# A small Pool-engine memset placed among the indirect gathers of the message-gathering loop, with its own scratch tile

A Trainium2 kernel in raw Bass, reviewed for correctness before it was run.

## The reference

~~~python
import numpy as np
import jax
import jax.numpy as jnp
def _softmax(x, axis=-1):
    return jax.nn.softmax(x, axis=axis)
def _gelu(x):
    return jax.nn.gelu(x, approximate=True)
def _silu(x):
    return jax.nn.silu(x)
def _sigmoid(x):
    return jax.nn.sigmoid(x)
def _layernorm(x, axis=-1, eps=1e-05):
    m = jnp.mean(x, axis=axis, keepdims=True)
    v = jnp.var(x, axis=axis, keepdims=True)
    return (x - m) / jnp.sqrt(v + eps)
def _scatter_add(tgt, idx, src, axis=0):
    return tgt.at[idx].add(src)
def _segment_sum(src, seg, n):
    return jax.ops.segment_sum(src, seg, n)
kernel_name = 'mk_gps_d1_gnn_r8_4bd44c'
def setup_inputs(seed: int=0):
    np.random.seed(seed)
    _w = jnp.asarray
    def _rec_inputs():
        import jax
        import jax.numpy as jnp
        _gk = jax.random.key(seed)
        x = -0.0003713 + 1 * jax.random.normal(jax.random.fold_in(_gk, 1), (6250, 256), jnp.float32)
        _s = jax.random.randint(jax.random.fold_in(_gk, 2), (100000,), 0, 6250, jnp.int32)
        _d = jax.random.randint(jax.random.fold_in(_gk, 3), (100000,), 0, 6250, jnp.int32)
        _loop = jnp.arange(6250, dtype=jnp.int32)
        src = jnp.concatenate([_s, _d, _loop])
        dst = jnp.concatenate([_d, _s, _loop])
        _o = jnp.argsort(dst, stable=True)
        src = src[_o]
        dst = dst[_o]
        edge_type_16 = jax.random.randint(jax.random.fold_in(_gk, 12), (206250,), 0, 16, jnp.int32)
        return (x, src, dst, edge_type_16)
    x, src, dst, edge_type_16 = _rec_inputs()
    def _L0_gnn_setup():
        import jax, jax.numpy as jnp
        import numpy as np
        NUM_NODES = 6250
        NUM_RELATIONS = 16
        HIDDEN_DIM = 256
        NUM_EDGES = 100000
        key = jax.random.key(seed)
        k_x, k_ei, k_et, k_wr, k_ws, k_b = jax.random.split(key, 6)
        x = jax.random.normal(k_x, (NUM_NODES, HIDDEN_DIM), dtype=jnp.float32)
        edge_index = jax.random.randint(k_ei, (2, NUM_EDGES), 0, NUM_NODES, dtype=jnp.int64)
        edge_type = jax.random.randint(k_et, (NUM_EDGES,), 0, NUM_RELATIONS, dtype=jnp.int64)
        lim = float(np.sqrt(6.0 / (HIDDEN_DIM + HIDDEN_DIM)))
        W_rel = jax.random.uniform(k_wr, (NUM_RELATIONS, HIDDEN_DIM, HIDDEN_DIM), minval=-lim, maxval=lim, dtype=jnp.float32)
        W_self = jax.random.uniform(k_ws, (HIDDEN_DIM, HIDDEN_DIM), minval=-lim, maxval=lim, dtype=jnp.float32)
        bias = jnp.zeros((HIDDEN_DIM,), dtype=jnp.float32)
        return {'x': x, 'edge_index': edge_index, 'edge_type': edge_type, 'W_rel': W_rel, 'W_self': W_self, 'bias': bias}
    _L0_gnn_all = _L0_gnn_setup()
    _L0_gnn_in = {k: v for k, v in _L0_gnn_all.items() if k in ('W_rel', 'W_self', 'bias')}
    del _L0_gnn_all
    def _L0_mix_setup():
        import math
        import jax, jax.numpy as jnp
        import numpy as np
        EPS_DIV = 1e-07
        EPS_NORM = 1e-12
        def _l2_normalize(x, axis):
            n = jnp.sqrt(jnp.sum(x * x, axis=axis, keepdims=True))
            return x / jnp.maximum(n, EPS_NORM)
        key = jax.random.key(seed)
        ks = jax.random.split(key, 5)
        b, N, C = (8, 512, 256)
        x = jax.random.normal(ks[0], (b, N, C), dtype=jnp.float32)
        W_qkv = jax.random.normal(ks[1], (C, 3 * C), dtype=jnp.float32) * (1.0 / math.sqrt(C))
        b_qkv = jax.random.normal(ks[2], (3 * C,), dtype=jnp.float32) * 0.02
        W_out = jax.random.normal(ks[3], (C, C), dtype=jnp.float32) * (1.0 / math.sqrt(C))
        b_out = jax.random.normal(ks[4], (C,), dtype=jnp.float32) * 0.02
        return {'x': x, 'W_qkv': W_qkv, 'b_qkv': b_qkv, 'W_out': W_out, 'b_out': b_out}
    _L0_mix_all = _L0_mix_setup()
    _L0_mix_in = {k: v for k, v in _L0_mix_all.items() if k in ('W_qkv', 'b_qkv', 'W_out', 'b_out')}
    del _L0_mix_all
    def _L0_ffn_setup():
        import jax, jax.numpy as jnp
        import numpy as np
        B, A = (512, 8)
        IN, OUT = (256, 256)
        SH1, SH2 = (256, 128)
        EH1, EH2 = (128, 64)
        E, TOPK = (4, 2)
        def _shared_mlp(x, W1, b1, W2, b2, W3, b3):
            h = jax.nn.relu(x @ W1 + b1)
            h = jax.nn.relu(h @ W2 + b2)
            return h @ W3 + b3
        def _experts_mlp(x, eW1, eb1, eW2, eb2, eW3, eb3):
            h = jax.nn.relu(jnp.einsum('baf,efh->ebah', x, eW1) + eb1[:, None, None, :])
            h = jax.nn.relu(jnp.einsum('ebah,ehg->ebag', h, eW2) + eb2[:, None, None, :])
            o = jnp.einsum('ebag,ego->ebao', h, eW3) + eb3[:, None, None, :]
            return jnp.moveaxis(o, 0, -1)
        key = jax.random.key(seed)
        ks = jax.random.split(key, 16)
        s = 0.05
        return {'x': jax.random.normal(ks[0], (B, A, IN), jnp.float32), 'sW1': jax.random.normal(ks[1], (IN, SH1), jnp.float32) * s, 'sb1': jnp.zeros((SH1,), jnp.float32), 'sW2': jax.random.normal(ks[2], (SH1, SH2), jnp.float32) * s, 'sb2': jnp.zeros((SH2,), jnp.float32), 'sW3': jax.random.normal(ks[3], (SH2, OUT), jnp.float32) * s, 'sb3': jnp.zeros((OUT,), jnp.float32), 'eW1': jax.random.normal(ks[4], (E, IN, EH1), jnp.float32) * s, 'eb1': jnp.zeros((E, EH1), jnp.float32), 'eW2': jax.random.normal(ks[5], (E, EH1, EH2), jnp.float32) * s, 'eb2': jnp.zeros((E, EH2), jnp.float32), 'eW3': jax.random.normal(ks[6], (E, EH2, OUT), jnp.float32) * s, 'eb3': jnp.zeros((E, OUT), jnp.float32), 'gW': jax.random.normal(ks[7], (IN, E), jnp.float32) * s, 'gb': jnp.zeros((E,), jnp.float32)}
    _L0_ffn_all = _L0_ffn_setup()
    _L0_ffn_in = {k: v for k, v in _L0_ffn_all.items() if k in ('sW1', 'sb1', 'sW2', 'sb2', 'sW3', 'sb3', 'eW1', 'eb1', 'eW2', 'eb2', 'eW3', 'eb3', 'gW', 'gb')}
    del _L0_ffn_all
    return {'x': x, 'src': src, 'dst': dst, 'edge_type_16': edge_type_16, 'L0_gnn_W_rel': _L0_gnn_in['W_rel'], 'L0_gnn_W_self': _L0_gnn_in['W_self'], 'L0_gnn_bias': _L0_gnn_in['bias'], 'L0_mix_W_qkv': _L0_mix_in['W_qkv'], 'L0_mix_b_qkv': _L0_mix_in['b_qkv'], 'L0_mix_W_out': _L0_mix_in['W_out'], 'L0_mix_b_out': _L0_mix_in['b_out'], 'L0_ffn_sW1': _L0_ffn_in['sW1'], 'L0_ffn_sb1': _L0_ffn_in['sb1'], 'L0_ffn_sW2': _L0_ffn_in['sW2'], 'L0_ffn_sb2': _L0_ffn_in['sb2'], 'L0_ffn_sW3': _L0_ffn_in['sW3'], 'L0_ffn_sb3': _L0_ffn_in['sb3'], 'L0_ffn_eW1': _L0_ffn_in['eW1'], 'L0_ffn_eb1': _L0_ffn_in['eb1'], 'L0_ffn_eW2': _L0_ffn_in['eW2'], 'L0_ffn_eb2': _L0_ffn_in['eb2'], 'L0_ffn_eW3': _L0_ffn_in['eW3'], 'L0_ffn_eb3': _L0_ffn_in['eb3'], 'L0_ffn_gW': _L0_ffn_in['gW'], 'L0_ffn_gb': _L0_ffn_in['gb']}
def reference(x, src, dst, edge_type_16, L0_gnn_W_rel, L0_gnn_W_self, L0_gnn_bias, L0_mix_W_qkv, L0_mix_b_qkv, L0_mix_W_out, L0_mix_b_out, L0_ffn_sW1, L0_ffn_sb1, L0_ffn_sW2, L0_ffn_sb2, L0_ffn_sW3, L0_ffn_sb3, L0_ffn_eW1, L0_ffn_eb1, L0_ffn_eW2, L0_ffn_eb2, L0_ffn_eW3, L0_ffn_eb3, L0_ffn_gW, L0_ffn_gb):
    import jax
    import jax.numpy as jnp
    def _L0_gnn_ref(x, edge_index, edge_type, W_rel, W_self, bias):
        import jax, jax.numpy as jnp
        import numpy as np
        NUM_NODES = 6250
        NUM_RELATIONS = 16
        HIDDEN_DIM = 256
        NUM_EDGES = 100000
        xw = jnp.einsum('nd,rdh->nrh', x, W_rel)
        src = edge_index[0]
        dst = edge_index[1]
        messages = xw[src, edge_type]
        agg = jax.ops.segment_sum(messages, dst, num_segments=NUM_NODES)
        out = agg + x @ W_self + bias
        return jax.nn.relu(out)
    def _L0_mix_ref(x, W_qkv, b_qkv, W_out, b_out):
        import math
        import jax, jax.numpy as jnp
        import numpy as np
        EPS_DIV = 1e-07
        EPS_NORM = 1e-12
        def _l2_normalize(x, axis):
            n = jnp.sqrt(jnp.sum(x * x, axis=axis, keepdims=True))
            return x / jnp.maximum(n, EPS_NORM)
        b, N, C = x.shape
        qkv = x @ W_qkv + b_qkv
        q, k, v = jnp.split(qkv, 3, axis=2)
        q = q - jnp.mean(q, axis=2, keepdims=True)
        k = k - jnp.mean(k, axis=2, keepdims=True)
        q2 = q * q
        k2 = k * k
        q2s = jnp.sum(q2, axis=2, keepdims=True)
        k2s = jnp.sum(k2, axis=2, keepdims=True)
        k2 = _l2_normalize(k2 / (k2s + EPS_DIV), axis=-2)
        q2 = _l2_normalize(q2 / (q2s + EPS_DIV), axis=-1)
        kv = jnp.einsum('bnc,bnd->bcd', k2, v)
        t2 = jnp.einsum('bnc,bcd->bnd', q2, kv) / math.sqrt(N)
        attn = v + t2
        return attn @ W_out + b_out
    def _L0_ffn_ref(x, sW1, sb1, sW2, sb2, sW3, sb3, eW1, eb1, eW2, eb2, eW3, eb3, gW, gb):
        import jax, jax.numpy as jnp
        import numpy as np
        B, A = (512, 8)
        IN, OUT = (256, 256)
        SH1, SH2 = (256, 128)
        EH1, EH2 = (128, 64)
        E, TOPK = (4, 2)
        def _shared_mlp(x, W1, b1, W2, b2, W3, b3):
            h = jax.nn.relu(x @ W1 + b1)
            h = jax.nn.relu(h @ W2 + b2)
            return h @ W3 + b3
        def _experts_mlp(x, eW1, eb1, eW2, eb2, eW3, eb3):
            h = jax.nn.relu(jnp.einsum('baf,efh->ebah', x, eW1) + eb1[:, None, None, :])
            h = jax.nn.relu(jnp.einsum('ebah,ehg->ebag', h, eW2) + eb2[:, None, None, :])
            o = jnp.einsum('ebag,ego->ebao', h, eW3) + eb3[:, None, None, :]
            return jnp.moveaxis(o, 0, -1)
        all_out = _experts_mlp(x, eW1, eb1, eW2, eb2, eW3, eb3)
        shared = _shared_mlp(x, sW1, sb1, sW2, sb2, sW3, sb3)
        gates = jax.nn.softmax(x @ gW + gb, axis=-1)
        topv, topi = jax.lax.top_k(gates, TOPK)
        topw = jax.nn.softmax(topv, axis=-1)
        sel = jnp.take_along_axis(all_out, topi[:, :, None, :], axis=-1)
        gated = jnp.sum(sel * topw[:, :, None, :], axis=-1)
        return shared + gated
    edge_index = jnp.stack([src, dst])
    xn = _layernorm(x, axis=-1)
    x = x + _L0_gnn_ref(xn, edge_index, edge_type_16, L0_gnn_W_rel, L0_gnn_W_self, L0_gnn_bias) + _L0_mix_ref(xn[None], L0_mix_W_qkv, L0_mix_b_qkv, L0_mix_W_out, L0_mix_b_out)[0]
    x = x + _L0_ffn_ref(_layernorm(x, axis=-1)[None], L0_ffn_sW1, L0_ffn_sb1, L0_ffn_sW2, L0_ffn_sb2, L0_ffn_sW3, L0_ffn_sb3, L0_ffn_eW1, L0_ffn_eb1, L0_ffn_eW2, L0_ffn_eb2, L0_ffn_eW3, L0_ffn_eb3, L0_ffn_gW, L0_ffn_gb)[0]
    return x
_drawn_inputs = setup_inputs
def setup_inputs(seed=0):
    import zlib
    import numpy as np
    out = dict(_drawn_inputs(seed))
    spreads = {'L0_gnn_bias': (0.0, 0.491),
     'L0_ffn_sb1': (0.0, 2.0),
     'L0_ffn_sb2': (0.0, 0.8),
     'L0_ffn_sb3': (0.0, 0.367),
     'L0_ffn_eb1': (0.0, 0.8),
     'L0_ffn_eb2': (0.0, 0.8),
     'L0_ffn_eb3': (0.0, 0.516),
     'L0_ffn_gb': (0.0, 0.8)}
    factors = {'L0_mix_b_out': 8.0,
     'L0_ffn_eW1': 5.64,
     'L0_ffn_eW2': 4.906,
     'L0_ffn_eW3': 3.939,
     'L0_ffn_gW': 3.75,
     'L0_ffn_sW1': 3.101}
    for name, (base, spread) in spreads.items():
        noise = np.random.default_rng([zlib.crc32(name.encode()), seed]).standard_normal(out[name].shape)
        drawn = base * np.exp(spread * noise) if base else spread * noise
        out[name] = jnp.asarray(drawn.astype(out[name].dtype))
    for name, factor in factors.items():
        out[name] = (out[name] * factor).astype(out[name].dtype)
    return out
~~~

## The kernel before

This version passed the check below.

Parts that the change does not touch are left out, as marked.

~~~python
from contextlib import ExitStack
from math import ceil, floor, sqrt
import numpy as np
import concourse.bass as bass
from concourse import mybir
from concourse.alu_op_type import AluOpType as ALU
F32 = mybir.dt.float32
F16 = mybir.dt.float16
I32 = mybir.dt.int32
ACT = mybir.ActivationFunctionType
AX = mybir.AxisListType
P = 128
D = 256
H = D // P
R = 16
N = 6250
E = 206250
T = -(-N // P)
TAIL = N - (T - 1) * P
NP = T * P
GN = 64
GT = P // GN
NG = T * GT
PAIRS = GN * R
DEG = E / N
BLOCKS = 18
CAP = BLOCKS * P
TB = GT * BLOCKS
BANK_N = 32
ROWS, ROW = 125, E // 125
EPAD = E + CAP
PADDST = 8191
SCALE = 64.0
EPS_LN, EPS_DIV, EPS_NORM = 1e-5, 1e-7, 1e-12
Z = 4.3
CH = 7
NEB = -(-E // P)
RH = R // 4
REL_LOADS = H * R // RH
MS = 3
L1 = 1 + -(-(T - 1) // MS)
PS = 3
J2 = (T - L1) // 2
EX, EH1, EH2 = 4, 128, 64
BIAS = 4 * D + EX
POST_C = 16 + P * H + 1 + P
RB = 6
OH = 12
U_AT = 3
AHEAD = 8
MSLOT = TB // MS
PSLOT = 2 * TB // PS
PE_AT = ((0, 1, 3, 10, 12, 17), (0, 9, 10, 16, 18, 22), (0, 9, 10, 16, 18, 22))
ACT_AT = ((1, 2, 5, 5, 7, 8, 13), (2, 9, 11, 12, 13, 14, 19), (2, 9, 11, 12, 13, 14, 19))
DVE_AT = ((0, 2, 4, 6, 8, 10, 14, 18), (1, 4, 10, 11, 14, 16, 20, 23), (1, 4, 10, 11, 14, 16, 20, 23))
PE_AT_0 = ((5, 11, 13, 18, 20, 23),) + PE_AT[1:]
ACT_AT_0 = ((7, 11, 13, 13, 14, 15, 21),) + ACT_AT[1:]
DVE_AT_0 = ((6, 9, 13, 13, 15, 18, 22, 23),) + DVE_AT[1:]
def windows():
    out = []
    for b in range(BLOCKS):
        lo = floor(P * b / DEG - Z * sqrt((DEG - 1) * P * b / DEG) / DEG)
        hi = ceil(P * (b + 1) / DEG + Z * sqrt((DEG - 1) * P * (b + 1) / DEG) / DEG) + 1
        if b < 2 * (GN // 8):
            lo, hi = min(lo, 8 * (b // 2)), max(hi, 8 * (b // 2) + 8)
        out.append((max(lo, 0), min(hi, GN)))
    return out
WIN = windows()
W16_ACT_AT = (12, 14)
WMAX = max(hi - lo for lo, hi in WIN) * R
LAST0 = max(b for b, (lo, hi) in enumerate(WIN) if lo < BANK_N)
FIRST1 = min(b for b, (lo, hi) in enumerate(WIN) if hi > BANK_N)
def build(nc, x, src, dst, etype, w_rel, w_self, g_bias, w_qkv, b_qkv, w_out, b_out, s_w1, s_b1,
          s_w2, s_b2, s_w3, s_b3, e_w1, e_b1, e_w2, e_b2, e_w3, e_b3, g_w, g_b,
          c_ident, c_iota, c_group, c_post, c_pad, out):
    ctx = ExitStack()
    with ctx:
        def sb(name, shape, dt=F32):
            return ctx.enter_context(nc.sbuf_tensor(name, shape, dt))
        def sem(name):
            return ctx.enter_context(nc.semaphore(name))
        table = nc.dram_tensor("table", (NP, 2 * D), F16).ap()
        sums_t = nc.dram_tensor("sums_t", (2 * NG * PAIRS, 2 * D), F16).ap()
        sums_d = nc.dram_tensor("sums_d", (NG * PAIRS, D), F32).ap()
        xnt_d = nc.dram_tensor("xnt_d", (T, P, 2 * D), F16).ap()
        q2nt_d = nc.dram_tensor("q2nt_d", (T, P, D), F32).ap()
        u_d = nc.dram_tensor("u_d", (T, P, D), F32).ap()
        src_p = nc.dram_tensor("src_p", (EPAD,), I32).ap()
        dst_p = nc.dram_tensor("dst_p", (EPAD,), I32).ap()
        typ_p = nc.dram_tensor("typ_p", (EPAD,), I32).ap()
        ident = sb("ident", [P, P])
        iota16 = sb("iota16", [P, PAIRS], F16)
        group_c = sb("group_c", [P, 2 * BLOCKS + 1])
        post_c = sb("post_c", [P, POST_C])
        ones = sb("ones", [P, P])
        zeros = sb("zeros", [P, 512])
        eps_ln = sb("eps_ln", [P, 1])
        wr = sb("wr", [P, 3, H, R, D], F16)
        wown = sb("wown", [P, H, 2 * D])
        wvo = wown[:, :, 0:D]
        wkq16 = sb("wkq16", [P, 3, H, 2 * D], F16)
        wown16 = sb("wown16", [P, 3, H, 2 * D], F16)
        wkq = sb("wkq", [P, H, 2 * D])
        m1 = sb("m1", [P, H, D])
        sw1 = sb("sw1", [P, H, D])
        ew1 = sb("ew1", [P, H, EX, EH1])
        sw2 = sb("sw2", [P, H, P])
        ew2 = sb("ew2", [P, EX, EH2])
        sw3 = sb("sw3", [P, D])
        ew3 = sb("ew3", [P, H, D])
        gw = sb("gw", [P, H, EX])
        bias_row = sb("bias_row", [1, BIAS])
        bias_left = sb("bias_left", [1, BIAS])
        bias_part = sb("bias_part", [1, 3, BIAS], F16)
        bias16 = sb("bias16", [3, BIAS], F16)
        ones16 = sb("ones16", [3, P], F16)
        b3 = sb("b3", [EX + 1, D])
        b1_col = sb("b1_col", [P, H + EX])
        b2_col = sb("b2_col", [P, 1 + H])
        idx_t = sb("idx_t", [P, NG + GT, BLOCKS], I32)
        key_t = sb("key_t", [P, NG + GT, BLOCKS])
        hot_v = sb("hot_v", [P, BLOCKS])
        idx_now = sb("idx_now", [P, 2, TB], I32)
        key_now = sb("key_now", [P, TB])
        ring = sb("ring", [P, TB, 2 * D], F16)
        hot = sb("hot", [P, OH, WMAX], F16)
        s_hi = sb("s_hi", [P, H, R, P], F16)
        s_lo = sb("s_lo", [P, H, R, P], F16)
        xnt_g = sb("xnt_g", [P, 2, H, P], F16)
        x_g = sb("x_g", [P, D])
        u_g = sb("u_g", [P, D])
        work = sb("work", [P, 20, D])
        (xn_m, xnt_m, k2, k2n, k4, q2, q4, q2n, q2nt, k2n_sum, k4_sum) = (work[:, j, :] for j in range(11))
        xnt_m = xnt_m.bitcast(F16)
        xn_m = (xn_m, work[:, 13, :], work[:, 14, :])
        tab_m = work[:, 11, :].bitcast(F16)
        (u_p, q2nt_p, x1, xn2, xn2t, h2, h2g, o_p) = (work[:, j, :] for j in range(8))
        h1 = work[:, 12:15, :].rearrange("p a (b n) -> p (a b) n", n=P)
        h2s = work[:, 15, 0:P]
        stat = sb("stat", [P, 32])
        gate = sb("gate", [P, 96])
        w5t = sb("w5t", [EX + 1, P])
        ring_f = ring[:, :, :].rearrange("p a b -> p (a b)").bitcast(F32)
        s_f, s_f2 = (own[:, :, :, :].rearrange("p a b c -> p (a b c)").bitcast(F32) for own in (s_hi, s_lo))
        def chunk(flat, width):
            return flat.rearrange("p (a b) -> p a b", b=width)
        xc = (chunk(ring_f[:, 0:CH * D], D), chunk(s_f[:, 0:CH * D], D))
        xnc = (chunk(ring_f[:, CH * D:2 * CH * D], D), chunk(s_f2[:, 0:CH * D], D))
        tabc = (chunk(ring[:, :, :].rearrange("p a b -> p (a b)")[:, 4 * CH * D:6 * CH * D], 2 * D),
                chunk(work[:, 12:12 + CH, :].rearrange("p a b -> p (a b)").bitcast(F16), 2 * D))
        rows = ring_f[0:ROWS, 3 * CH * D:3 * CH * D + ROW].bitcast(I32)
        nxt = ring_f[0:ROWS, 3 * CH * D + ROW:3 * CH * D + 2 * ROW].bitcast(I32)
        wr_f = wr[:, :, :, :, :].rearrange("p a b c d -> p (a b c d)").bitcast(F32)
        src_g, dst_g, typ_g = (wr_f[0:NG, j * CAP:(j + 1) * CAP].bitcast(I32) for j in range(3))
        key_g, srcf_g = (wr_f[0:NG, j * CAP:(j + 1) * CAP] for j in (3, 4))
        wstage = (work[:, 12:12 + RH, :], work[:, 12 + RH:12 + 2 * RH, :])
        st = sb("st", [P, CH, 6])
        mv = sb("mv", [P, CH, 2])
        rstd = sb("rstd", [P, CH])
        ec = sb("ec", [P, 8])
        ei = sb("ei", [P, 2], I32)
        rfb = sb("rfb", [ROWS, NG])
        bad = sb("bad", [P, 4])
        wvt_s = work[:, 2:4, :]
        wo_s = work[:, 4:6, :]
        wq_s = work[:, 6:12, :].rearrange("p (h c) d -> p h (c d)", h=H)
        bv_col = sb("bv_col", [P, H])
        bvb = sb("bvb", [P, H, P])
        bvo_b = sb("bvo_b", [P, D])
        pcol = sb("pcol", [P, 8])
        carrier = sb("carrier", [P, 1])
        flag = sb("flag", [1, 1], I32)
        flag_f = sb("flag_f", [1, 1])
        gp_i = sb("gp_i", [P, 5], I32)
        gp_f = sb("gp_f", [P, 3])
        gp_rows = ring[:, 0, :]
        gp_was, gp_new = ring_f[:, D:2 * D], ring_f[:, 2 * D:3 * D]
        gp_same = ring[:, 3, 0:P]
        gp_earlier = ring_f[:, 4 * D:4 * D + P]
        gp_keys = ring_f[:, 4 * D + P:5 * D]
        gp_parts = ring[:, 6:8, :]
        gp_left = ring_f[:, 8 * D:9 * D]
        banks = [ctx.enter_context(nc.psum_tensor(f"bank{i}", [P, 512], F32)) for i in range(8)]
        GB = banks[4]
        B5, B6, B7 = banks[5:8]
        names = """search_in consts_in x_in0 x_in1 weights_in mixing_in bias_in rel_in0 rel_in1 pad_made edges_pad
            rows_in next_in ln_done sd_ready xn_ready hi_ready lo_ready tab_out0 tab_out1 rf_ready rf_wide
            row_ready row_got start_ready edges_got edges_kf srcf_ready turned turned_k turned_s prep_dve
            prep_act rel_lo mixw_pe idx_ready keys_ready hot_ready blocks_used hi_done lo_done w_done xg_in
            u_half u_ready u_out bias_parts batches bad_ready flag_sum flag_ready gp_clear gp_in0 gp_in1 gp_in2
            gp_key gp_wide gp_made gp_got gp_sum gp_new gp_out gp_row_in gp_row_made gp_row_out gp_done dve_g
            m_qtc m_q_out m_qt m_q2 m_q4 m_nb m_q2n m_sum m_in m_turned m_xnt m_xnt_out m_k m_k2 m_k2n m_k4
            m_used m_xn m_xh w16_ready w16_hi w16_lo mix_dve mix_act mix_pe p_in p_sd p_mix p_x1 p_ln p_xn2 p_xt
            p_xtc p_log p_h1s p_h1e p_h1 p_max p_exp p_gmax p_exp2 p_w5 p_wt p_wtc p_wb p_l2 p_h2 p_h2g p_l3
            p_out out_done dve_c dve_c2 dve_p dve_m""".split()
        s = {n: sem(n) for n in names}
        x_in, tab_out, rel_in = ([s[f"{n}{buf}"] for buf in range(2)] for n in ("x_in", "tab_out", "rel_in"))
        got = [sem(f"got{i}") for i in range(TB // RB)]
        block = ctx.enter_context(nc.Block())
        def chunk_rows(c):
            return slice(c * CH * P, (c + 1) * CH * P)
        NC_P = T // CH
        CHUNKS = (NC_P - NC_P // 2, NC_P // 2)
        assert NC_P == 7
        @block.sync
        def _(sp):
            sp.dma_start(rows, dst.rearrange("(r c) -> r c", c=ROW)).then_inc(s["rows_in"], 16)
            def ln_in(n, buf):
                c = 2 * n + buf
                own = xc[buf]
                if isinstance(c, int) and c == NC_P - 1:
                    sp.dma_start(own[:, 0:CH - 1, :], x[(NC_P - 1) * CH * P:(T - 1) * P, :]
                                 .rearrange("(j p) d -> p j d", p=P)).then_inc(x_in[buf], 16)
                    sp.wait_ge(s["pad_made"], 1)
                    sp.dma_start(own[0:TAIL, CH - 1, :], x[(T - 1) * P:N, :]).then_inc(x_in[buf], 16)
                else:
                    sp.dma_start(own, x[bass.ds(c * (CH * P), CH * P), :]
                                 .rearrange("(j p) d -> p j d", p=P)).then_inc(x_in[buf], 16)
            def ln_out(n, buf, fetch=True):
                c = 2 * n + buf
                if fetch:
                    sp.wait_ge(s["xn_ready"], c + 1)
                    ln_in(n + 1, buf)
                sp.wait_ge(s["lo_ready"], c + 1)
                sp.dma_start(table[bass.ds(c * (CH * P), CH * P), :].rearrange("(j p) d -> p j d", p=P),
                             tabc[buf]).then_inc(tab_out[buf], 16)
            ln_in(0, 0)
            sp.dma_start(group_c[:, :], c_group).then_inc(s["search_in"], 16)
            sp.dma_start(ident[:, :], c_ident).then_inc(s["search_in"], 16)
            ln_in(0, 1)
            for k, (full, own) in enumerate(((dst_p, dst), (src_p, src), (typ_p, etype))):
                sp.dma_start(full[0:E].rearrange("(r c) -> r c", c=ROW),
                             own.rearrange("(r c) -> r c", c=ROW)).then_inc(s["edges_pad"], 16)
                sp.dma_start(full[E:EPAD].rearrange("(r c) -> r c", c=P),
                             c_pad[k, :].rearrange("(r c) -> r c", c=P)).then_inc(s["edges_pad"], 16)
            sp.dma_start(iota16[:, :], c_iota).then_inc(s["consts_in"], 16)
            sp.dma_start(post_c[:, :], c_post).then_inc(s["consts_in"], 16)
            with sp.Fori(0, NC_P // 2 - 1) as k:
                ln_out(k, 0)
                ln_out(k, 1)
            def rel_load(k):
                h, r0 = k * RH // R, k * RH % R
                if k >= 2:
                    sp.wait_ge(s["rel_lo"], k - 1)
                sp.dma_start(wstage[k % 2], w_rel[r0:r0 + RH, h * P:(h + 1) * P, :].rearrange("r p c -> p r c"))\
                  .then_inc(rel_in[k % 2], 16)
            ln_out(NC_P // 2 - 1, 0)
            sp.dma_start(wq_s, w_qkv.rearrange("(h p) c -> p h c", p=P)).then_inc(s["mixing_in"], 16)
            sp.dma_start(wo_s, w_out.rearrange("(h p) c -> p h c", p=P)).then_inc(s["mixing_in"], 16)
            sp.dma_start(wown[:, :, D:2 * D], w_self.rearrange("(h p) c -> p h c", p=P))\
              .then_inc(s["mixing_in"], 16)
            ln_out(NC_P // 2 - 1, 1, fetch=False)
            ln_out(NC_P // 2, 0, fetch=False)
            sp.wait_ge(tab_out[1], CHUNKS[1] * 16)
            rel_load(0)
            rel_load(1)
            def m_load(m):
                if not isinstance(m, int) or m:
                    sp.wait_ge(s["m_xn"], m)
                sp.dma_start(tab_m, table[bass.ds(m * P, P), :]).then_inc(s["m_in"], 16)
            def m_store(m):
                sp.wait_ge(s["m_xnt"], m + 1)
                sp.dma_start(xnt_d[bass.ds(m, 1), :, :].rearrange("o p d -> (o p) d"), xnt_m)\
                  .then_inc(s["m_xnt_out"], 16)
            def m_store_q(m):
                sp.wait_ge(s["m_qtc"], m + 1)
                sp.dma_start(q2nt_d[bass.ds(m, 1), :, :].rearrange("o p d -> (o p) d"), q2nt)\
                  .then_inc(s["m_q_out"], 16)
            def g_load(t, m_now):
                sp.wait_ge(s["m_xnt_out"], m_now * 16)
                if not isinstance(t, int) or t:
                    sp.wait_ge(s["u_ready"], t)
                sp.dma_start(xnt_g[:, :, :, :].rearrange("p w h n -> p (w h n)"),
                             xnt_d[bass.ds(t, 1), :, :].rearrange("o p d -> (o p) d"))\
                  .then_inc(s["xg_in"], 16)
                if isinstance(t, int) and t == T - 1:
                    sp.dma_start(x_g[0:TAIL, :], x[(T - 1) * P:N, :]).then_inc(s["xg_in"], 16)
                else:
                    sp.dma_start(x_g[:, :], x[bass.ds(t * P, P), :]).then_inc(s["xg_in"], 16)
            def g_store(t):
                sp.wait_ge(s["u_ready"], t + 1)
                sp.dma_start(u_d[bass.ds(t, 1), :, :].rearrange("o p d -> (o p) d"), u_g[:, :])\
                  .then_inc(s["u_out"], 16)
            for dram, tile in ((s_w1, sw1), (s_w2, sw2), (g_w, gw)):
                sp.dma_start(tile[:, :, :], dram.rearrange("(h p) c -> p h c", p=P))\
                  .then_inc(s["weights_in"], 16)
            for k in range(2, REL_LOADS):
                rel_load(k)
            for h in range(H):
                sp.dma_start(ew1[:, h, :, :], e_w1[:, h * P:(h + 1) * P, :].rearrange("e p c -> p e c"))\
                  .then_inc(s["weights_in"], 16)
            sp.dma_start(ew2[:, :, :], e_w2.rearrange("e p c -> p e c")).then_inc(s["weights_in"], 16)
            sp.dma_start(sw3[:, :], s_w3).then_inc(s["weights_in"], 16)
            sp.dma_start(ew3[:, :, :], e_w3.rearrange("e p c -> (e p) c").rearrange("(h q) c -> q h c", h=H))\
              .then_inc(s["weights_in"], 16)
            sp.wait_ge(s["mix_dve"], 1)
            for k in range(3):
                sp.dma_start(bias16[k:k + 1, :], bias_part[0:1, k, :]).then_inc(s["bias_parts"], 16)
            for buf in range(2):
                sp.wait_ge(tab_out[buf], CHUNKS[buf] * 16)
            sp.wait_ge(s["mixw_pe"], 3)
            def sp_g_and_m(t):
                m = MS * t - 2
                m_store(m)
                m_load(m + 2)
                m_store_q(m)
                m_store(m + 1)
                g_load(t, m + 2)
                if not isinstance(t, int) or t < L1 - 1:
                    m_load(m + 3)
                m_store_q(m + 1)
                m_store(m + 2)
                if not isinstance(t, int) or t < L1 - 1:
                    m_load(m + 4)
                m_store_q(m + 2)
                g_store(t)
            m_load(0)
            m_load(1)
            m_store(0)
            g_load(0, 1)
            m_load(2)
            m_store_q(0)
            g_store(0)
            with sp.Fori(1, L1 - 1) as i:
                sp_g_and_m(i)
            sp_g_and_m(L1 - 1)
            def p_load(p, stored):
                if not isinstance(p, int) or p:
                    sp.wait_ge(s["p_x1"], p)
                sp.dma_start(q2nt_p, q2nt_d[bass.ds(p, 1), :, :].rearrange("o p d -> (o p) d"))\
                  .then_inc(s["p_in"], 16)
                if isinstance(p, int) and p == T - 1:
                    return
                sp.wait_ge(s["u_out"], stored * 16)
                sp.dma_start(u_p, u_d[bass.ds(p, 1), :, :].rearrange("o p d -> (o p) d"))\
                  .then_inc(s["p_in"], 16)
            def p_store(p):
                sp.wait_ge(s["p_out"], p + 1)
                if isinstance(p, int) and p == T - 1:
                    sp.dma_start(out[(T - 1) * P:N, :], o_p[0:TAIL, :]).then_inc(s["out_done"], 16)
                else:
                    sp.dma_start(out[bass.ds(p * P, P), :], o_p).then_inc(s["out_done"], 16)
            sp.wait_ge(s["mix_pe"], 2)
            sp.wait_ge(s["m_q_out"], T * 16)
            def sp_g_and_p(j):
                t, p = 2 * j + L1, PS * j
                g_load(t, T)
                p_load(p + 1, t)
                p_store(p)
                g_store(t)
                g_load(t + 1, T)
                p_load(p + 2, t + 1)
                p_store(p + 1)
                p_load(p + 3, t + 1)
                p_store(p + 2)
                if not isinstance(j, int) or j < J2 - 1:
                    g_store(t + 1)
            p_load(0, L1)
            sp_g_and_p(0)
            with sp.Fori(1, J2 - 1) as j:
                sp_g_and_p(j)
            sp_g_and_p(J2 - 1)
            p_store(T - 1)
            sp.wait_ge(s["out_done"], T * 16)
            for buf in range(2):
                sp.wait_ge(tab_out[buf], CHUNKS[buf] * 16)
        @block.gpsimd
        def _(pool):
            pool.memset(ones[:, :], 1.0).then_inc(s["idx_ready"], 1)
            pool.memset(zeros[:, :], 0.0).then_inc(s["idx_ready"], 1)
            pool.memset(hot_v[:, :], 1.0).then_inc(s["idx_ready"], 1)
            pool.memset(idx_t[:, NG:NG + GT, :], 0)
            pool.memset(bad[:, :], 0.0).then_inc(s["idx_ready"], 1)
            pool.memset(gate[:, :], 1.0).then_inc(s["idx_ready"], 1)
            pool.memset(eps_ln[:, :], EPS_LN).then_inc(s["idx_ready"], 1)
            def ln_pool(n, buf):
                c = 2 * n + buf
                pool.wait_ge(s["hi_ready"], c + 1)
                pool.tensor_tensor(tabc[buf][:, :, D:2 * D], xnc[buf], tabc[buf][:, :, 0:D], ALU.subtract)\
                    .then_inc(s["lo_ready"], 1)
            pool.wait_ge(s["row_ready"], 1)
            pool.indirect_dma_start(key_g[:, 0:ROW].bitcast(I32), None,
                                    dst.rearrange("(r c) -> r c", c=ROW),
                                    bass.IndirectOffsetOnAxis(ap=ei[0:NG, 0:1], axis=0),
                                    bounds_check=ROWS - 1, oob_is_err=False).then_inc(s["row_got"], 16)
            ln_pool(0, 0)
            ln_pool(0, 1)
            pool.wait_ge(s["edges_pad"], 96)
            pool.wait_ge(s["start_ready"], 1)
            for full, own in ((dst_p, dst_g), (src_p, src_g), (typ_p, typ_g)):
                pool.indirect_dma_start(own, None,
                                        full[0:(EPAD // CAP) * CAP].rearrange("(r c) -> r c", c=CAP),
                                        bass.IndirectOffsetOnAxis(ap=ei[0:NG, 1:2], axis=1),
                                        bounds_check=E, oob_is_err=False).then_inc(s["edges_got"], 16)
            with pool.Fori(1, NC_P // 2) as k:
                ln_pool(k, 0)
                ln_pool(k, 1)
            ln_pool(NC_P // 2, 0)
            pool.wait_ge(s["turned_s"], 5)
            for buf in range(2):
                pool.wait_ge(tab_out[buf], CHUNKS[buf] * 16)
            def indices(t, parity):
                pool.tensor_copy(idx_now[:, parity, :],
                                 idx_t[:, bass.ds(GT * t, GT), :].rearrange("p g b -> p (g b)"))\
                    .then_inc(s["idx_ready"], 1)
            def gather(t, parity, own):
                pool.wait_ge(s["idx_ready"], t + 7)
                for b in range(TB):
                    if b == BLOCKS:
                        if not isinstance(t, int) or t:
                            for r in range(TB // RB):
                                pool.wait_ge(got[r], t * (RB * 16))
                        indices(t + 1, 1 - parity)
                    if b % RB == 0 and (not isinstance(t, int) or t):
                        pool.wait_ge(s["blocks_used"], (t - 1) * TB + b + RB)
                        pool.sem_inc(s["batches"], 1)
                    pool.indirect_dma_start(ring[:, b, :], None, own,
                                            bass.IndirectOffsetOnAxis(ap=idx_now[:, parity, b:b + 1], axis=0),
                                            oob_is_err=False)\
                        .then_inc(got[b // RB], 16)
            def gather_all(own):
                indices(0, 0)
                gather(0, 0, own)
                with pool.Fori(0, T // 2) as k:
                    gather(2 * k + 1, 1, own)
                    gather(2 * k + 2, 0, own)
            pool.wait_ge(s["flag_ready"], 1)
            general = pool.value_load(flag[0:1, 0:1])
            with pool.If(general > 0):
                with pool.Fori(0, NG * PAIRS // (2 * P)) as k:
                    pool.dma_start(sums_d[bass.ds(k * (2 * P), 2 * P), :].rearrange("(p a) d -> p (a d)", a=2),
                                   zeros[:, :]).then_inc(s["gp_clear"], 16)
                pool.wait_ge(s["gp_clear"], NG * PAIRS // (2 * P) * 16)
                with pool.Fori(0, NEB) as k:
                    for j, full in enumerate((src_p, dst_p, typ_p)):
                        pool.dma_start(gp_i[:, j:j + 1], full[bass.ds(k * P, P)].rearrange("(p a) -> p a", a=1))\
                            .then_inc(s[f"gp_in{j}"], 16)
                    pool.wait_ge(s["gp_key"], k + 1)
                    pool.sem_inc(s["batches"], 1)
                    pool.indirect_dma_start(gp_rows, None, table[:, :],
                                            bass.IndirectOffsetOnAxis(ap=gp_i[:, 0:1], axis=0),
                                            bounds_check=NP - 1, oob_is_err=False).then_inc(s["gp_got"], 16)
                    pool.indirect_dma_start(gp_was, None, sums_d[:, :],
                                            bass.IndirectOffsetOnAxis(ap=gp_i[:, 3:4], axis=0),
                                            bounds_check=NG * PAIRS - 1, oob_is_err=False).then_inc(s["gp_got"], 16)
                    pool.wait_ge(s["gp_new"], k + 1)
                    pool.sem_inc(s["batches"], 1)
                    pool.indirect_dma_start(sums_d[:, :], bass.IndirectOffsetOnAxis(ap=gp_i[:, 4:5], axis=0), gp_new,
                                            None, bounds_check=NG * PAIRS - 1, oob_is_err=False)\
                        .then_inc(s["gp_out"], 16)
                    pool.wait_ge(s["gp_out"], k * 16 + 16)
                    pool.sem_inc(s["batches"], 1)
                with pool.Fori(0, NG * PAIRS // P) as k:
                    pool.dma_start(gp_was, sums_d[bass.ds(k * P, P), :]).then_inc(s["gp_row_in"], 16)
                    pool.wait_ge(s["gp_row_made"], k + 1)
                    pool.sem_inc(s["batches"], 1)
                    pool.dma_start(sums_t[bass.ds(k * (2 * P), 2 * P), :].rearrange("(p a) d -> p a d", a=2),
                                   gp_parts).then_inc(s["gp_row_out"], 16)
                    pool.wait_ge(s["gp_row_out"], k * 16 + 16)
                    pool.sem_inc(s["batches"], 1)
                blocks8 = idx_t[:, 0:NG, 0:2 * (GN // 8)].rearrange("p g (c a) -> p g c a", a=2)
                pool.iota(blocks8, [[2 * PAIRS, NG], [2 * P, GN // 8], [1, 2]], base=0, channel_multiplier=2)
                pool.iota(key_t[:, 0:NG, 0:2 * (GN // 8)].rearrange("p g (c a) -> p g c a", a=2),
                          [[0, NG], [P, GN // 8], [0, 2]], base=0, channel_multiplier=1,
                          allow_small_or_imprecise_dtypes=True)
                pool.memset(idx_t[:, 0:NG, 2 * (GN // 8):BLOCKS], 0)
                pool.memset(key_t[:, 0:NG, 2 * (GN // 8):BLOCKS], -1.0)
                pool.memset(hot_v[:, 0:2 * (GN // 8):2], SCALE)
                pool.drain().then_inc(s["gp_done"], 1)
                pool.wait_ge(s["gp_done"], 1)
                gather_all(sums_t)
            with pool.If(general < 1):
                gather_all(table)
        @block.scalar
        def _(act):
            act.wait_ge(s["idx_ready"], 6)
            act.activation(rstd[:, 0:1], eps_ln[:, 0:1], ACT.Sqrt).then_inc(s["sd_ready"], 1)
            act.wait_ge(s["sd_ready"], 1)
            def ln_act(n, buf):
                c = 2 * n + buf
                act.wait_ge(s["ln_done"], c + 1)
                act.activation(rstd[:, :], mv[:, :, 1], ACT.Sqrt, bias=eps_ln[:, 0:1]).then_inc(s["sd_ready"], 1)
                act.wait_ge(s["xn_ready"], c + 1)
                if not isinstance(n, int) or n:
                    act.wait_ge(tab_out[buf], n * 16)
                act.activation(tabc[buf][:, :, 0:D], xnc[buf], ACT.Copy).then_inc(s["hi_ready"], 1)
            ln_act(0, 0)
            ln_act(0, 1)
            for row, tile in ((b_qkv[D:2 * D], bias_row[0:1, 0:D]), (b_qkv[0:D], bias_row[0:1, D:2 * D]),
                              (b_out, bias_row[0:1, 2 * D:3 * D]), (g_bias, bias_row[0:1, 3 * D:4 * D]),
                              (g_b, bias_row[0:1, 4 * D:BIAS]), (s_b3, b3[EX:EX + 1, :])):
                act.dma_start(tile, row.rearrange("(a c) -> a c", a=1)).then_inc(s["bias_in"], 16)
            act.dma_start(b3[0:EX, :], e_b3).then_inc(s["bias_in"], 16)
            act.wait_ge(s["edges_pad"], 96)
            act.dma_start(nxt, dst_p[1:E + 1].rearrange("(r c) -> r c", c=ROW)).then_inc(s["next_in"], 16)
            ln_act(1, 0)
            ln_act(1, 1)
            with nc.allow_non_contiguous_dma(reason="biases as columns"):
                for col, tile in ((s_b1.rearrange("(h p) -> p h", p=P), b1_col[:, 0:H]),
                                  (e_b1.rearrange("e p -> p e"), b1_col[:, H:H + EX]),
                                  (s_b2.rearrange("(a p) -> p a", p=P), b2_col[:, 0:1]),
                                  (e_b2.rearrange("e p -> (e p)").rearrange("(h q) -> q h", h=H), b2_col[:, 1:1 + H]),
                                  (b_qkv[2 * D:3 * D].rearrange("(h p) -> p h", p=P), bv_col[:, :])):
                    act.dma_start(tile, col).then_inc(s["bias_in"], 16)
            act.wait_ge(s["edges_got"], 48)
            act.activation(srcf_g, src_g, ACT.Copy).then_inc(s["srcf_ready"], 1)
            ln_act(2, 0)
            ln_act(2, 1)
            for k in range(5):
                act.wait_ge(s["turned"], k + 1)
                b0, nb = 4 * k, min(4, BLOCKS - 4 * k)
                act.activation(idx_t[:, 0:NG, b0:b0 + nb].rearrange("p g b -> p b g"),
                               banks[k][:, 0:nb * P].rearrange("p (b c) -> p b c", c=P)[:, :, 0:NG], ACT.Copy)\
                    .then_inc(s["turned_s"], 1)
            ln_act(NC_P // 2, 0)
            act.wait_ge(s["turned_k"], 5)
            for k in range(REL_LOADS):
                h, r0 = k * RH // R, k * RH % R
                act.wait_ge(rel_in[k % 2], (k // 2 + 1) * 16)
                act.activation(wr[:, 0, h, r0:r0 + RH, :], wstage[k % 2], ACT.Copy, scale=SCALE)\
                    .then_inc(s["prep_act"], 1)
                act.activation(wr[:, 2, h, r0:r0 + RH, :], wstage[k % 2], ACT.Copy)\
                    .then_inc(s["prep_act"], 1)
            def hi_part(t, g, q):
                n0 = g * GN + q * BANK_N
                act.wait_ge(s["blocks_used"], t * TB + g * BLOCKS + (LAST0, BLOCKS - 1)[q] + 1)
                if g + q == 0 and (not isinstance(t, int) or t):
                    act.wait_ge(s["w_done"], t)
                for h in range(H):
                    act.activation(s_hi[:, h, :, n0:n0 + BANK_N],
                                   banks[2 * q + h][:, :].rearrange("p (n r) -> p r n", r=R),
                                   ACT.Copy, scale=1.0 / SCALE).then_inc(s["hi_done"], 1)
            def m_act(m, step):
                later = not isinstance(m, int) or m > 0
                if step == "xt":
                    act.wait_ge(s["m_turned"], m + 1)
                    if later:
                        act.wait_ge(s["m_xnt_out"], m * 16)
                    act.activation(xnt_m[:, 0:D], B7[:, 0:D], ACT.Copy, scale=1.0 / SCALE).then_inc(s["m_xh"], 1)
                elif step == "sq":
                    act.wait_ge(s["m_k"], m + 1)
                    if later:
# ... lines 543 to 557 left out
            M_AT = {1: "xt", 3: "sq", 7: "k4", 11: "qt"}
# ... lines 559 to 612 left out
            STEPS = ["sd", "xt", "exp", "h1s", "exp2", "h1e", "h2"]
# ... lines 614 to 631 left out
        def _(dve):
# ... lines 633 to 637 left out
            def ln_dve(n, buf):
# ... lines 639 to 641 left out
                K = 2 * CH + 1
# ... lines 643 to 807 left out
            NM = 6
# ... lines 809 to 846 left out
            M_AT = {1: "xt", 2: "xn", 4: "k", 9: "sum"}
            WEIGHTS_AT = [0, 1, 2, 3, 4, 5, 6, 7, 8, 9, 11, 12, 14, 15, 16]
# ... lines 849 to 870 left out
            with dve.If(general > 0):
                with dve.Fori(0, NEB) as k:
                    NL = 6
# ... lines 874 to 895 left out
                with dve.Fori(0, NG * PAIRS // P) as k:
                    NR = 3
# ... lines 898 to 941 left out
            NPC = 16
# ... lines 943 to 1009 left out
            STEPS = ["x1", "xn2", "max", "gate", "gate2", "wt", "h2g", "out"]
# ... lines 1011 to 1034 left out
        def _(pe):
# ... lines 1036 to 1157 left out
            M_AT = {0: "xt", 2: "kq", 8: "sum", 11: "qt"}
# ... lines 1159 to 1257 left out
            STEPS = ["mix", "xt", "l1", "wt", "l2", "l3"]
# ... lines 1259 to 1276 left out
_INS = ["x", "src", "dst", "edge_type_16", "L0_gnn_W_rel", "L0_gnn_W_self", "L0_gnn_bias", "L0_mix_W_qkv",
# ... lines 1278 to 1280 left out
def consts():
    ident = np.eye(P, dtype=np.float32)
    iota = np.tile(np.arange(PAIRS, dtype=np.float16), (P, 1))
# ... lines 1284 to 1297 left out
def kernel(**inputs):
# ... lines 1299 to 1302 left out
    for name, a in [(n, inputs[n]) for n in _INS] + list(consts().items()):
        a = np.ascontiguousarray(a)
        arrays[name] = a
        args.append(nc.dram_tensor(name, a.shape, mybir.dt.from_np(a.dtype), kind="ExternalInput").ap())
    args.append(nc.dram_tensor("out", (N, D), F32, kind="ExternalOutput").ap())
# ... lines 1308 to 1311 left out
~~~

## The change

The change puts a one-element Pool instruction in front of each indirect gather, so that the software-generated DMAs are no longer issued back to back. A new `[1, 1]` tile `between` receives the write, and nothing consumes it. The gathered rows, their indices, the ring slots and the semaphore protocol stay as they were, so the outputs should be unchanged.

~~~diff
--- before.py
+++ after.py
@@ -170,8 +170,9 @@
         pcol = sb("pcol", [P, 8])
         carrier = sb("carrier", [P, 1])
         flag = sb("flag", [1, 1], I32)
         flag_f = sb("flag_f", [1, 1])
+        between = sb("between", [1, 1])
         gp_i = sb("gp_i", [P, 5], I32)
         gp_f = sb("gp_f", [P, 3])
         gp_rows = ring[:, 0, :]
         gp_was, gp_new = ring_f[:, D:2 * D], ring_f[:, 2 * D:3 * D]
@@ -413,8 +414,9 @@
                         indices(t + 1, 1 - parity)
                     if b % RB == 0 and (not isinstance(t, int) or t):
                         pool.wait_ge(s["blocks_used"], (t - 1) * TB + b + RB)
                         pool.sem_inc(s["batches"], 1)
+                    pool.memset(between[:, :], 0.0)
                     pool.indirect_dma_start(ring[:, b, :], None, own,
                                             bass.IndirectOffsetOnAxis(ap=idx_now[:, parity, b:b + 1], axis=0),
                                             oob_is_err=False)\
                         .then_inc(got[b // RB], 16)
~~~

## The check

The check is the build for the chip, then a run in the instruction-level simulator with its race detector on. The run must end, and the outputs must be finite and agree with the reference within bounds. The ways it can end:

A. it passes
B. a data race: two accesses to the same memory (SBUF, PSUM or DRAM) that nothing orders, a PSUM bank conflict among them
C. a semaphore race: a wait that different increments can meet, or an increment or clear that is not ordered with a wait and can change what the wait sees
D. deadlock or hang: instructions wait on each other for ever, whether the build finds the cycle, the simulator stops, or the run times out
E. NaN or inf turns up in an output or on the way
F. wrong values: finite, but they differ from the reference by more than the check allows
G. a read of memory that was never written or still holds another tile's data, or an access out of bounds
H. the build refuses the kernel: no space, an operand or instruction that the hardware rules do not allow, or a check of the builder such as low-precision accumulation
I. the chip stops the program with an error

## The review, before the run

**Data path.** `ring`, `idx_now`, `table`, `sums_t` and the PSUM banks keep their writers and readers. `between` is a separate allocation, not a view of `ring`, `work` or `wr`, and nothing reads it. Its value is finite, so no path leads to wrong values, NaN or an unwritten read.

**Semaphore counts.** The memset carries no `then_inc`.
- The six initial increments of `idx_ready` plus `indices(0, 0)` give 7, which meets `pool.wait_ge(s["idx_ready"], t + 7)` at t = 0. Each later `indices` adds one.
- `got[r]` rises by 6 × 16 = 96 per trip, which matches `t * (RB * 16)`.
- The `blocks_used` target `(t - 1) * TB + b + RB` and the `batches` increment are unchanged.
- No new wait exists, so no new cycle can form.

**Ordering of the gather itself.** The memset falls after the waits and `sem_inc`, and before the DMA. The DMA still follows its waits in Pool program order. `idx_now` is still protected by `idx_ready`, and its rewrite by the `got` waits.

**Space.** Adding up the `sb` calls gives about 209,300 bytes per partition, taking `WMAX` = 256 and therefore 6,144 bytes for `hot`. The budget is about 212,992 bytes (208 KiB). Four more bytes fit, even with modest padding of the small tiles.

**Legality.** A GpSimd memset of one fp32 element at one partition in SBUF is an ordinary instruction. The value needs no cast and PSUM is not touched. Each traced gather body gains 36 instructions, which is no size concern.

**The tile `between`.** This is the doubtful place. `gather` is traced once for t = 0 and twice in a loop of 24 trips, so 49 gathers run. Each issues 36 memsets, 1,764 in all, and every one writes the same four bytes.

From b = 0 to b = 1 the Pool stream is memset, `indirect_dma_start`, memset. The first memset increments nothing, and no wait separates it from the second. The waits at `b % RB == 0` and `b == BLOCKS` concern `blocks_used` and `got`. Even they leave b = 1 to 5 bare in each batch. The `then_inc` on the gather reports the DMA's completion, and Pool does not wait for it before the next memset.

So these are write-after-write pairs ordered only by their place in one engine's stream. On silicon this is probably harmless. By the Trainium skill's "GPSIMD Engine Reference", one core owns partition 0 and takes its instructions in turn. That page also says that completion gates only whatever waits on the instruction's semaphore, and that it does not hold back the next Pool instruction. A detector that asks for a completion edge has none here.

The existing code suggests that such an edge is required. The table warm-up on ScalarE writes `rstd[:, 0:1]`, increments `sd_ready`, and then runs `act.wait_ge(s["sd_ready"], 1)` before `ln_act` overwrites `rstd` on that same engine. That wait appears to serve only a same-engine write-after-write.

Elsewhere Pool also waits on its own completions, as in `pool.drain().then_inc(s["gp_done"], 1)` followed by the wait. The visible rewrites of `idx_now` and `hot_v` have waits between them. No visible Pool code rewrites the same bytes without one.

The closing doubt is whether the detector exempts write-after-write on an in-order engine. If it does, nothing else in the change can fail. A separate element per memset would shrink the problem but not remove it, because later trips would rewrite the same elements. An increment on each memset with a wait before the next would close it.

**Least trust:** `pool.memset(between[:, :], 0.0)` against its own next execution, already at t = 0, b = 0 and 1.

Chances: A 0.37, B 0.57, C 0.01, D 0.01, E 0.005, F 0.01, G 0.005, H 0.015, I 0.005.

Forecast: B.

## The result

The version failed with a data race.

~~~text
RaceCondition: Single-core race (core 0)
WRITE(between) without proper synchronization with prior op WRITE(between) which is Pool instruction #25, but this WRITE is only synchronized with Pool instructions through #24.
Prior Instruction I-1166 :  PL Memset wait:S[idx_ready]>=7 out=[dt.float32@between_set:[[1, 1], [1, 1]]] mode=Const constant=0 
Current Instruction I-1170 :  PL Memset out=[dt.float32@between_set:[[1, 1], [1, 1]]] mode=Const constant=0 
~~~

## The repair

A later version passed the same check. Against the failing version:

~~~diff
--- before.py
+++ after.py
@@ -165,19 +165,19 @@
         wo_s = work[:, 4:6, :]
         wq_s = work[:, 6:12, :].rearrange("p (h c) d -> p h (c d)", h=H)
         bv_col = sb("bv_col", [P, H])
         bvb = sb("bvb", [P, H, P])
         bvo_b = sb("bvo_b", [P, D])
         pcol = sb("pcol", [P, 8])
         carrier = sb("carrier", [P, 1])
         flag = sb("flag", [1, 1], I32)
         flag_f = sb("flag_f", [1, 1])
-        between = sb("between", [1, 1])
+        between = sb("between", [1, 2 * TB])
         gp_i = sb("gp_i", [P, 5], I32)
         gp_f = sb("gp_f", [P, 3])
         gp_rows = ring[:, 0, :]
         gp_was, gp_new = ring_f[:, D:2 * D], ring_f[:, 2 * D:3 * D]
         gp_same = ring[:, 3, 0:P]
         gp_earlier = ring_f[:, 4 * D:4 * D + P]
         gp_keys = ring_f[:, 4 * D + P:5 * D]
         gp_parts = ring[:, 6:8, :]
         gp_left = ring_f[:, 8 * D:9 * D]
@@ -409,19 +409,19 @@
                 for b in range(TB):
                     if b == BLOCKS:
                         if not isinstance(t, int) or t:
                             for r in range(TB // RB):
                                 pool.wait_ge(got[r], t * (RB * 16))
                         indices(t + 1, 1 - parity)
                     if b % RB == 0 and (not isinstance(t, int) or t):
                         pool.wait_ge(s["blocks_used"], (t - 1) * TB + b + RB)
                         pool.sem_inc(s["batches"], 1)
-                    pool.memset(between[:, :], 0.0)
+                    pool.memset(between[:, parity * TB + b:parity * TB + b + 1], 0.0)
                     pool.indirect_dma_start(ring[:, b, :], None, own,
                                             bass.IndirectOffsetOnAxis(ap=idx_now[:, parity, b:b + 1], axis=0),
                                             oob_is_err=False)\
                         .then_inc(got[b // RB], 16)
             def gather_all(own):
                 indices(0, 0)
                 gather(0, 0, own)
                 with pool.Fori(0, T // 2) as k:
                     gather(2 * k + 1, 1, own)
~~~

## Which parts matter

Each of these was run through the same check:

- only the part of the repair at lines 174 to 174 (from `between = sb("between", [1, 1])`) of the failing version: failed with a data race, as before
- only the part of the repair at lines 418 to 418 (from `pool.memset(between[:, :], 0.0)`) of the failing version: was refused by the build ("IndexError: slice (Some(1), Some(2), None) for dimension 1 is out of range [0, 1] for [1, 1] /   line 368, in build: @block.gpsimd /   line 473, in _: gather_all(sums_t)")

## Why

The changed body of `gather` runs `pool.memset(between[:, :], 0.0)` once per block, and `between` is a single fp32 element. Every execution therefore writes the same four bytes. The memset carries no `then_inc`, so no semaphore reports its completion directly.

The message identifies the first pair. The prior instruction is a `Memset` with `wait:S[idx_ready]>=7`. That wait is `pool.wait_ge(s["idx_ready"], t + 7)` with t = 0, and it stands directly before the loop over `b`. At t = 0 the waits under `b % RB == 0` are skipped, so the first instruction after it is the memset of b = 0.

The current instruction prints the same output and no wait. It is the memset of b = 1, because only the gather of b = 0 lies between the two. That gather increments `got[0]`, and Pool does not wait on it here.

The detector counts completed Pool instructions as a prefix. The first memset is Pool instruction #25. The most the second is known to follow is #24, which is consistent with the `tensor_copy` in `indices(0, 0)` whose increment the wait consumes. Place in Pool's queue did not count as order here, so the two writes are reported.

The repair is two lines, and both are needed.
- Widening alone, to `[1, 2 * TB]` or 72 elements, still raced. `between[:, :]` then writes the whole row at every block.
- Slicing alone was refused by the build. With TB = 2 × 18 = 36 and parity 0, block 1 asks for columns 1 to 2 of a one-column tile.

Together, each block of a trip writes column `parity * TB + b`, so no two memsets of one trip share bytes. Neighbouring trips use different halves.

A column comes back two trips later, and existing waits order that rewrite. In trip t+1, `indices(t + 2, ...)` runs at `b == BLOCKS`, after every memset of trip t, and raises `idx_ready` to t + 9. Trip t+2 opens by waiting for t + 9. By the detector's prefix rule this covers the whole of trip t.

One half would be tighter. The opening wait of trip t+1 reaches only the `tensor_copy` in the middle of trip t, so blocks 18 to 35 of trip t would lie beyond it. Other waits in the trip might still cover them; `[1, TB]` was not run.

By the detector's rule the repair is a cure: no unordered pair remains, and nothing has been switched off. No line of it is unrelated.

The evidence does not show whether an increment and wait per memset would pass; that was not run.

## On a chip

Harm is unlikely: both writes store 0.0 to one element on partition 0, nothing reads `between`, and the Trainium skill's "GPSIMD Engine Reference" gives that partition to one core, which goes on to the next instruction only when its share of the last is finished. This rests on that page and on the code; no chip run is shown.

## The review in hindsight

The forecast was right, down to t = 0 and blocks 0 and 1. The deciding step was to see that "The first memset increments nothing, and no wait separates it from the second". It was backed by the same-engine `sd_ready` wait that ScalarE already uses for a plain overwrite of `rstd`.

One step was wrong: "A separate element per memset would shrink the problem but not remove it, because later trips would rewrite the same elements." It assumed that no edge joins trips. The review had itself counted `idx_ready` rising by one per trip against `t + 7`. Following that wait back to the `tensor_copy` it consumes, and taking every earlier Pool instruction as complete by the prefix rule that the message shows, makes a rewrite two trips later ordered. The repair that passed uses separate elements, doubled by parity.

## What to carry to other kernels

A scratch write that nobody reads is still a write: when it repeats to the same bytes on one engine, look for a completion increment and a wait between two executions, since this detector did not take Pool's queue order as one. To remove such a race by giving each write its own bytes, find the trip at which the bytes come round again and check which instruction the waits in between prove complete. Resize the tile and change the slice together; here either alone failed.
